# A change to a kernel

A Trainium2 kernel in Tile for eight cores. Each change is traced through the code before it is run; then its result is given, and at the end why.

## The inputs

From the reference program:

~~~python
kernel_name = 'mk_vit_tower_d1_tok_img768_r4_71fe2c'
~~~

The reference program's inputs, by name, type and shape, before any split over the cores:

~~~text
x: bfloat16 [16, 3, 128, 128]
L0_tok_patch_w: bfloat16 [192, 3, 16, 16]
L0_tok_patch_b: bfloat16 [192]
L0_tok_ln_g: bfloat16 [192]
L0_tok_ln_b: bfloat16 [192]
L0_tok_qkv_w: bfloat16 [192, 576]
L0_tok_qkv_b: bfloat16 [576]
L0_tok_proj_w: bfloat16 [192, 192]
L0_tok_proj_b: bfloat16 [192]
L0_tok_ff1_w: bfloat16 [192, 768]
L0_tok_ff1_b: bfloat16 [768]
L0_tok_ff2_w: bfloat16 [768, 192]
L0_tok_ff2_b: bfloat16 [192]
L0_attn_w_in: bfloat16 [576, 192]
L0_attn_w_out: bfloat16 [192, 192]
L0_ffn_w_fc: bfloat16 [768, 192]
L0_ffn_b_fc: bfloat16 [768]
L0_ffn_w_proj: bfloat16 [192, 768]
L0_ffn_b_proj: bfloat16 [192]
L0_ffn_alpha_e: bfloat16 [3]
L0_ffn_alpha_r: bfloat16 [3]
~~~

## The kernel

This version passes the check below. Parts that the changes do not touch are left out, as marked.

~~~python
import numpy as np
from concourse import mybir
import concourse.bass as bass
F32 = mybir.dt.float32
BF = mybir.dt.bfloat16
F16 = mybir.dt.float16
I16 = mybir.dt.int16
ALU = mybir.AluOpType
ACT = mybir.ActivationFunctionType
AX = mybir.AxisListType
ET = mybir.EngineType
MAGIC = 12582912.0
O16 = 1536.0
D = 192
FF = 768
NLE = "natural_log_exp_and_others"
def input_shard_spec():
    return {"x": (("core_a", "core_b", "hbm"), None, None, None)}
def _tables():
    c = np.zeros((128, D + 6), np.float32)
    pos = np.arange(64, dtype=np.float32)[:, None]
    i = np.arange(D // 2, dtype=np.float32)[None, :]
# ... lines 23 to 53 left out
def kernel(tc, ins, outs):
    nc = tc.nc
    with tc.manual_schedule(engines={ET.PE, ET.Activation, ET.DVE, ET.Pool}):
        _body(tc, nc, ins, outs[0])
def _body(tc, nc, ins, out):
    V, S, P, T, SY = nc.vector, nc.scalar, nc.gpsimd, nc.tensor, nc.sync
# ... lines 60 to 72 left out
    ):
        def sb(shape, dt, name):
            return ap.tile(list(shape), dt, name=name)
        def wt(shape, dt, name):
            return wp.tile(list(shape), dt, name=name)
        def pa(shape, dt=F32):
            return psA.tile(list(shape), dt, name="pa", tag="pa")
        def ph(shape=(128, 512), dt=F32):
            return psH.tile(list(shape), dt, name="hp", tag="hp")
        def pq(shape=(128, 3, 512), dt=F32):
            return psS.tile(list(shape), dt, name="sp", tag="sp")
        def ph2():
            ts = [ph(), ph()]
            return ts, (lambda u: ts[u // 3][:, (u % 3) * 128 : (u % 3) * 128 + 128])
        def flat(t_):
            return t_.rearrange("p a b -> p (a b)")
        def mm(o_, l, r, first, last=True):
            T.matmul(o_, lhsT=l, rhs=r, start=first, stop=last, skip_group_check=True)
        recvs = {}
        for k, n in (("c1", 4), ("c2", 1), ("c3", 1), ("c4", 2), ("c5", 2)):
            recvs[k] = sb([128, 33, n], F32, "recv_" + k)
        recv6 = sb([96, 8, 16], F32, "recv6")
        gath = sb([128, 2, 4, D], BF, "gath")
        idb = wt([128, 128], BF, "idb")
        S.dma_start(out=idb[:], in_=itab[:])
        pw_nat = wt([96, 2, FF], BF, "pw_nat")
        pwin = ins["L0_tok_patch_w"].rearrange("(t p) c h w -> p t (c h w)", p=96)
        for t in range(2):
            SY.dma_start(out=pw_nat[:, t, :], in_=pwin[:, t, :])
        X = wt([96, 16, 128], BF, "X")
# ... lines 103 to 110 left out
        def vec(pre, k):
            return ins["L0_" + pre + k][:].unsqueeze(0)
        def rowload(pre, k):
            nonlocal pos
            n = ins["L0_" + pre + k].shape[0]
            P.dma_start(out=rows[0:1, pos : pos + n], in_=vec(pre, k))
            off[k] = pos
            pos += n
        def row(k, a=0, n=None):
            return rows[0:1, off[k] + a : off[k] + a + n]
        def load(eng, src, shape, name, dt=BF):
            t_ = wt(shape, dt, name)
            eng.dma_start(out=t_[0 : src.shape[0]] if src.shape[0] != shape[0] else t_[:], in_=src)
            return t_
        def wsrc(key, pat, p):
            return ins[key].rearrange(pat, p=p)
        g_t = load(S, ins["L0_tok_ln_g"][:].unsqueeze(0).to_broadcast([128, D]), [128, D], "g_t")
        lb_t = load(S, ins["L0_tok_ln_b"][:].unsqueeze(0).to_broadcast([128, D]), [128, D], "lb_t")
        ct = load(SY, ctab[:], [128, cn.shape[1]], "ct", F32)
        S.preload_act_table_set(NLE)
        ff1w = load(SY, wsrc("L0_tok_ff1_w", "(t p) f -> p t f", 96), [97, 2, FF], "ff1w")
        ff2w = load(SY, wsrc("L0_tok_ff2_w", "(t p) f -> p t f", 128), [128, 6, D], "ff2w")
        qkvw = load(SY, wsrc("L0_tok_qkv_w", "(t p) f -> p t f", 96), [97, 2, 3 * D], "qkvw")
        win = load(SY, wsrc("L0_attn_w_in", "(p t) f -> p t f", 96), [96, 6, D], "win")
        mt = load(SY, mtab[:], [64, mn.shape[1]], "mt")
        bt = load(SY, btab[:], [128, bn.shape[1]], "bt")
        wout = load(SY, wsrc("L0_attn_w_out", "(p t) f -> p t f", 96), [96, 2, D], "wout")
# ... lines 138 to 141 left out
        P.dma_start(out=ff1w[96:97, 1, :], in_=vec("tok_", "ff1_b"))
        rowload("tok_", "ff2_b")
        P.dma_start(out=qkvw[96:97, 1, :], in_=vec("tok_", "qkv_b"))
        rowload("ffn_", "alpha_e")
        rowload("ffn_", "alpha_r")
        P.dma_start(out=projw[96:97, 1, :], in_=vec("tok_", "proj_b"))
# ... lines 148 to 150 left out
        idf = idf_t[:]
# ... lines 152 to 159 left out
        ones = wt([1, 128], BF, "ones")
# ... lines 161 to 177 left out
            xt_tiles[name] = [sb([96, 128], BF, name + "0"), sb([97, 128], BF, name + "1")]
            if name != "zT":
                V.memset(xt_tiles[name][1][96:97, :], 1.0)
        mx = sb([128, 4], F32, "mx")
        V.memset(mx[:], 0.0)
        am4 = sb([128, 2], F32, "am4")
        V.memset(am4[:], 0.0)
        am5 = sb([128, 2], F32, "am5")
        V.memset(am5[:], 0.0)
        dps = psD.tile([128, 512], F32, name="dps")
        def warm(n, cols=512):
            for _ in range(n):
                T.matmul(dps[:, 0:cols], lhsT=dum[:, 0:128], rhs=dum[:, 0:cols], start=True, stop=True, skip_group_check=True)
        def copy_round(o_, src, scale, off_):
            S.activation(o_, src, ACT.Copy, bias=off_, scale=scale)
        def rstd_of(var, n, name):
            p = var.shape[0]
            ln_ = sb([p, n], F32, name + "_l")
            S.activation(ln_[:], var, ACT.Ln, bias=eps[0:p])
            rs = sb([p, n], F32, name + "_rs")
            S.activation(rs[:], ln_[:], ACT.Exp, scale=-0.5)
            return rs
        def ln_stats(src, name):
            st = sb([128, 6], F32, name + "_st")
            V.bn_stats(st[:], src)
            mv = sb([128, 2], F32, name + "_mv")
            V.bn_aggr(mv[:], st[:])
            return mv, rstd_of(mv[:, 1:2], 1, name)
        warm(7)
        pwT = wt([96, 8, D], BF, "pwT")
        pwv = pw_nat[:].rearrange("p t (m s) -> p t m s", s=8)
        xp = pq()[:, 0, 0:D]
        tps = [ph([96, 4, D], BF), ph([96, 4, D], BF)]
        for t in range(2):
            for s_ in range(8):
                T.transpose(tps[s_ // 4][:, s_ % 4, t * 96 : t * 96 + 96], pwv[:, t, :, s_], idb[0:96, 0:96])
            warm(1)
        V.tensor_copy(pwT[:, 0:4, :], tps[0][:])
        S.copy(pwT[:, 4:8, :], tps[1][:])
        warm(1)
        for s_ in range(8):
            mm(xp, X[:, :, s_::16], pwT[:, s_, :], s_ == 0, False)
        mm(xp, ones[:], row("patch_b", 0, D), False)
# ... lines 221 to 226 left out
        x0b = sb([128, D], BF, "x0b")
        V.scalar_tensor_tensor(x0b[:], xg[:], rs[:], bpe[:], ALU.mult, ALU.add)
        def evac2(src, name, split=True):
            o_ = xt_tiles[name]
            V.tensor_copy(o_[0][:], src[0][:])
            (S.copy if split else V.tensor_copy)(o_[1][0:96, :], src[1][:])
            return o_
        def transpose_bf(src, name):
            tp = [pa([96, 128], BF) for t in range(2)]
            for t in range(2):
                T.transpose(tp[t][:], src[:, t * 96 : t * 96 + 96], idb[:])
            return evac2(tp, name)
        def ff_hidden(xT, w1, name):
            ts, at = ph2()
            hT = sb([128, 6, 128], BF, name)
            for f in range(6):
                fs = slice(f * 128, f * 128 + 128)
                for kk in range(2):
                    mm(at(f), w1[0 : 96 + kk, kk, fs], xT[kk][:], f % 3 == 0 and kk == 0, kk == 1)
            for i in range(2):
                S.activation(flat(hT[:, 3 * i : 3 * i + 3, :]), ts[i][:, 0:384], ACT.Gelu_apprx_tanh)
            return hT
        V.tensor_copy(idf, idb[:])
        warm(4)
        x0T = transpose_bf(x0b, "x0T")
        x0 = sb([128, D], F32, "x0")
        V.scalar_tensor_tensor(x0[:], xg[:], rs[:], bpe[:], ALU.mult, ALU.add)
        warm(1)
        h0 = ff_hidden(x0T, ff1w, "h0")
        warm(1)
        S.preload_act_table_set(NLE)
        def colmax(col, p, name):
            ps = pa([128, 128])
            T.transpose(ps[:, 0:p], col.to_broadcast([p, 128]), idf[0:p, 0:p])
            o_ = sb([128, 1], F32, name)
            jk = sb([128, p], F32, name + "_jk")
            V.tensor_scalar(jk[:], ps[:, 0:p], 1.0 / 127.0, 1e-8 / 127.0, ALU.mult, ALU.max, accum_out=o_[:])
            return o_
        ae = row("alpha_e", 0, 3).unsqueeze(2).to_broadcast([1, 3, 3])
        ar = row("alpha_r", 0, 3).unsqueeze(1).to_broadcast([1, 3, 3])
        wcol = [sb([96, 1], F32, f"wcol{i}") for i in range(2)]
        V.tensor_reduce(wcol[0][:], win[:], AX.XY, ALU.max, apply_absolute_value=True)
        for base in (0, 32):
            V.tensor_tensor(arow[:, base : base + 9].rearrange("p (a b) -> p a b", b=3), ae, ar, ALU.mult)
        swi = colmax(wcol[0][:], 96, "swi")
        iwi = sb([128, 1], F32, "iwi")
        V.reciprocal(iwi[:], swi[:])
        wq = sb([96, 6, D], F16, "wq")
        P.tensor_scalar(wq[:], win[:], iwi[0:96], O16, ALU.mult, ALU.add)
        idh = wt([128, 128], F16, "idh")
        P.tensor_copy(idh[:], idb[:])
        yp = [pa([96, 128]) for t in range(2)]
        for t in range(2):
            mm(yp[t][:], row("ff2_b", t * 96, 96), ones[:], True, False)
        for f in range(6):
            for t in range(2):
                mm(yp[t][:], ff2w[:, f, t * 96 : t * 96 + 96], h0[:, f, :], False, f == 5)
        yT = evac2(yp, "yT")
        def headcols(w, t, par):
            return w[:, t, 2 * D : 3 * D].rearrange("p (h r d) -> p h r d", r=2, d=16)[:, :, par, :]
        def qkv_mms(xT, w, biased):
            qk = [ph([96, 2, 128]), ph([96, 2, 128])]
            vp = pa([128, 2, 96])
            kn = [96, 97 if biased else 96]
            for i in (1, 0):
                for t in range(2):
                    for kk in range(2):
                        mm(qk[i][:, t, :], w[0 : kn[kk], kk, i * D + t * 96 : i * D + t * 96 + 96], xT[kk][0 : kn[kk], :],
                           t == 0 and kk == 0, kk == 1)
            for par in range(2):
                for b in range(2):
                    for kk in range(2):
                        mm(vp[64 * par : 64 * par + 64, b, :], xT[kk][0 : kn[kk], b * 64 : b * 64 + 64],
                           headcols(w, kk, par)[0 : kn[kk]], b == 0 and kk == 0, kk == 1)
            return qk[0], qk[1], vp
        def scores(qT, kbd, init=None):
            sp = pq()
            for part in range(2):
                if part == 0 and init is None:
                    continue
                for j in range(3):
                    for t in range(2):
                        for b in range(2):
                            js = slice(32 * j, 32 * j + 32)
                            T.matmul(sp[64 * b : 64 * b + 64, j, t * 128 : t * 128 + 128],
                                     lhsT=init[js, 0:64] if part == 0 else qT[js, t, b * 64 : b * 64 + 64],
                                     rhs=kbd[js, t, b].rearrange("p r k -> p (r k)"),
                                     start=(t == 0 and (part == 0 or init is None)), stop=True, skip_group_check=True)
            return sp
        def av(cp, aT, vbd, first=True, last=True):
            for j in range(3):
                for t in range(2):
                    for b in range(2):
                        hp_ = 3 * t + j
                        T.matmul(cp[t][32 * j : 32 * j + 32, b * 64 : b * 64 + 64],
                                 lhsT=vbd[:, b, hp_ * 32 : hp_ * 32 + 32],
                                 rhs=aT(2 * j + t, b),
                                 start=(first and b == 0), stop=last, skip_group_check=True)
        def vview(t_, par):
            return t_[64 * par : 64 * par + 64].rearrange("p b (h r d) -> p b h r d", r=2, d=16)[:, :, :, par, :]
# ... lines 327 to 335 left out
            V.tensor_scalar(kb1v[:, :, par, :], kv4, m01[par], None, ALU.mult)
        for par in range(2):
            S.copy(vview(vbd1, par), vp[64 * par : 64 * par + 64].rearrange("p b (h d) -> p b h d", d=16))
        warm(1)
        sp1 = scores(qT1, kb1)
        for j in range(3):
            for t in range(2):
# ... lines 343 to 346 left out
        acol = wt([64, 1], F32, "acol")
        V.tensor_copy(acol[:], acp[:])
        nm1 = sb([128, 12], BF, "nm1")
        V.tensor_reduce(nm1[:].rearrange("p (j u) -> p j u", u=4), sp1[:, :, 0:256].rearrange("p j (u k) -> p j u k", k=64), AX.X, ALU.max)
        wqT = wt([96, 2, 3 * D], BF, "wqT")
        def wq_half(kk):
            tp = ph([96, 6, 96], F16)
            for t in range(6):
                T.transpose(tp[:, t, :], wq[:, t, kk * 96 : kk * 96 + 96], idh[0:96, 0:96])
            copy_round(wqT[:, kk, :].rearrange("p (e t) -> p t e", t=6), tp[:], 1.0, -O16)
        wq_half(0)
        warm(1)
        nmp = pa([12, 128], BF)
        T.transpose(nmp[:], nm1[:], idb[:])
        nmT = sb([12, 128], BF, "nmT")
# ... lines 362 to 373 left out
        mo = wt([64, FF], BF, "mo")
# ... lines 375 to 389 left out
        def w0_mask(ps, g):
            for i in range(2):
                mm(ps[:, i * D : i * D + D], mo6[:, 2 * g + i, :], mt[:, 0:D], i == 0, True)
                mm(ps[:, 384 + i : 385 + i], mo6[:, 2 * g + i, :], ones64[:], False, True)
        def w0_mul(ps, g):
            gs = slice(2 * g, 2 * g + 2)
            V.tensor_tensor(w0m[:, gs, 0:D], wfc[:, gs, :], ps[:, 0:384].rearrange("p (a b) -> p a b", a=2), ALU.mult)
            V.tensor_tensor(w0m[:, gs, D], bfc[:, gs], ps[:, 384:386], ALU.mult)
        def w1_mask(ps, t, hh):
            mm(ps[0:96, 0:384], mt[:, t * 96 : t * 96 + 96], mo[:, hh * 384 : hh * 384 + 384], True)
        def w1_mul(ps, t, hh):
            hs = slice(hh * 384, hh * 384 + 384)
            V.tensor_tensor(w1m[:, t, hs], wpr[:, t, hs], ps[0:96, 0:384], ALU.mult)
        w0T = wt([97, 2, FF], BF, "w0T")
        def w0_T(tp, t):
            n = 96 + t
            for f in range(6):
                T.transpose(tp[0:n, f, :], w0m[:, f, t * 96 : t * 96 + n], idb[:])
            S.copy(w0T[0:n, t, :].rearrange("p (e t) -> p t e", t=6), tp[0:n])
        w1T = wt([128, 6, D], BF, "w1T")
        def w1_T(tp, g):
            for f3 in range(3):
                f = g * 3 + f3
                for t in range(2):
                    T.transpose(tp[:, f3, t * 96 : t * 96 + 96], w1m[:, t, f * 128 : f * 128 + 128], idb[0:96, 0:96])
            S.copy(w1T[:, g * 3 : g * 3 + 3, :], tp[:])
        warm(2)
        c1T = xt_tiles["c1T"]
        for t in range(2):
            V.tensor_tensor(c1T[t][0:96, :], cp1[t][:], rd1[:, t, :], ALU.mult)
        xt_ = [pa([96, 128]) for t in range(2)]
        for t in range(2):
            mm(xt_[t][:], idb[0:96, 0:96], x0T[t][0:96, :], True, False)
            for kk in range(2):
                mm(xt_[t][:], projw[0 : 96 + kk, kk, t * 96 : t * 96 + 96], c1T[kk][:], False, kk == 1)
        ps3 = pq()
        for g in range(3):
            w0_mask(ps3[:, g], g)
        x1T = evac2(xt_, "x1T", split=False)
        for g in range(3):
            w0_mul(ps3[:, g], g)
        h1 = ff_hidden(x1T, ff1w, "h1")
        S.preload_act_table_set(NLE)
        x1p = pa([128, D])
        for kk in range(2):
            mm(x1p[:], c1T[kk][:], projw[0 : 96 + kk, kk, :], kk == 0, kk == 1)
        swo = colmax(wcol[1][:], 96, "swo")
        iwo = sb([128, 1], F32, "iwo")
        V.reciprocal(iwo[:], swo[:])
        x1 = sb([128, D], F32, "x1")
        V.tensor_tensor(x1[:], x1p[:], x0[:], ALU.add)
        wo = sb([96, 2, D], F16, "wo")
        P.tensor_scalar(wo[:], wout[:], iwo[0:96], O16, ALU.mult, ALU.add)
        x2p = pa([128, D])
        mm(x2p[:], ones[:], row("ff2_b", 0, D), True, False)
        for f in range(6):
            mm(x2p[:], h1[:, f, :], ff2w[:, f, :], False, f == 5)
        wq_half(1)
        ps3 = pq()
        w1_mask(ps3[:, 0], 0, 0)
        w1_mask(ps3[:, 1], 1, 0)
        x2 = sb([128, D], F32, "x2")
        V.tensor_tensor(x2[:], x2p[:], x1[:], ALU.add)
        b1s = wt([1, D], BF, "b1s")
        bufs = [r[:] for r in recvs.values()] + [recv6[:], gath[:]]
        with tc.collective(replica_groups=[list(range(8))], shared_outs=bufs, sems=8) as cc:
            sems = list(cc.sems)
            def quad(cols, dst):
                n = dst.shape[1]
                V.tensor_reduce(dst, cols.unsqueeze(2).to_broadcast([128, n, 32]), AX.X, ALU.max, apply_transpose=True)
            def send(q, key):
                rv, n = recvs[key], q.shape[1]
                sem = sems.pop(0)
                src = q[0::32].unsqueeze(1).to_broadcast([4, 128, n])
                inc = cc.remote_dma_broadcast_einops(rv[:, 0:32, :].rearrange("p (r a) n -> p r a n", a=4), src,
                                                     remote_sem=sem, repeat="R a p n -> S p R a n")
                g_ = sb([128, n if key == "c1" else 1], F32, key + "_g")
                waited = []
                def recv(cols=(0,)):
                    if not waited:
                        cc.wait_inc(sem, inc, acquire=[rv[:]])
                    waited.append(1)
                    for i in cols:
                        src = rv[:, :, i] if key == "c1" else rv[:].rearrange("p x n -> p (x n)")
                        jk = sb([128, src.shape[1]], F32, f"{key}_jk{i}")
                        V.tensor_scalar(jk[:], src, 1.0 / 127.0, -1e30, ALU.mult, ALU.max, accum_out=g_[:, i : i + 1])
                    return g_
                return recv
            def inv(g_, key):
                iv = sb([128, g_.shape[1]], F32, key + "_iv")
                V.reciprocal(iv[:], g_[:])
                return g_, iv
            def i16(t_):
                v = t_.bitcast(I16)
                if len(v.shape) == 2:
                    return v.rearrange("p (d z) -> p d z", z=2)[:, :, 0]
                return v.rearrange("p n (d z) -> p n d z", z=2)[:, :, :, 0]
            sv = sb([128, 4], F32, "sv")
            V.memset(sv[:, 0:1], 1.0)
            V.tensor_copy(sv[:, 1:4], swi[:].to_broadcast([128, 3]))
            fl1 = sb([128, 4], F32, "fl1")
            V.reciprocal(fl1[:], sv[:])
            V.tensor_scalar_mul(recvs["c1"][:, 32, :], fl1[:], 1e-8)
            mv2, rs2 = ln_stats(x2[:], "ln2")
            w1_mul(ps3[:, 0], 0, 0)
            warm(3)
            zb = sb([128, D], BF, "zb")
            V.tensor_scalar(zb[:], x2[:], mv2[:, 0:1], rs2[:], ALU.subtract, ALU.mult)
# ... lines 498 to 506 left out
            q1 = sb([128, 4], F32, "q1")
            quad(mx[:], q1[:])
            rcv = send(q1[:], "c1")
            w1_mul(ps3[:, 1], 1, 0)
            woT = wt([96, 2, D], F16, "woT")
            tp = pa([96, 2, 2, 96], F16)
            for kk in range(2):
                for t in range(2):
                    T.transpose(tp[:, kk, t, :], wo[:, t, kk * 96 : kk * 96 + 96], idh[0:96, 0:96])
            copy_round(woT[:].rearrange("p k (e t) -> p k t e", t=2), tp[:], 1.0, -O16)
            warm(6)
            g1 = rcv((1, 2))
            i1 = sb([128, 4], F32, "i1")
            V.reciprocal(i1[:, 1:3], g1[:, 1:3])
            tq = sb([96, 2, 128], F16, "tq")
# ... lines 522 to 528 left out
                V.tensor_scalar(kb2v[:, :, par, :], tkv, -O16, m01[par], ALU.add, ALU.mult)
            warm(2)
            sp2 = scores(tq, kb2, init=cneg)
            rcv((3, 0))
            i1b = sb([128, 4], F32, "i1b")
            V.reciprocal(i1b[:], g1[:])
            s4p = g1
            s4 = sb([128, 4], F32, "s4")
            V.tensor_tensor(s4[:], s4p[:], sv[:], ALU.mult)
            sqk = sb([128, 1], F32, "sqk")
            V.tensor_scalar(sqk[:], s4[:, 1:2], s4[:, 2:3], 0.25, ALU.mult, ALU.mult)
            fl2 = sb([128, 1], F32, "fl2")
            V.reciprocal(fl2[:], sqk[:])
            V.tensor_scalar_mul(recvs["c2"][:, 32, :], fl2[:], 1e-8)
            tv = sb([128, 2, 96], F16, "tv")
            copy_round(tv[:], vp[:], i1b[:, 3:4], O16)
            am = sb([128, 1], F32, "am")
            V.tensor_reduce(am[:], sp2[:, :, 0:256], AX.XY, ALU.max, apply_absolute_value=True)
            q2 = sb([128, 1], F32, "q2")
            quad(am[:], q2[:])
            rcv = send(q2[:], "c2")
            for par in range(2):
                copy_round(vview(vbd2, par), tv[64 * par : 64 * par + 64].rearrange("p b (h d) -> p b h d", d=16), 1.0, -O16)
            w0_T(ph([97, 6, 128], BF), 0)
            warm(3)
            w0_T(ph([97, 6, 128], BF), 1)
            warm(4)
            nm2 = sb([128, 12], F32, "nm2")
            V.tensor_reduce(nm2[:].rearrange("p (j u) -> p j u", u=4), sp2[:, :, 0:256].rearrange("p j (u k) -> p j u k", k=64), AX.X, ALU.max, negate=True)
            g2, i2 = inv(rcv(), "c2")
            cm = sb([128, 12], F32, "cm")
            V.tensor_scalar(cm[:], nm2[:], i2[:], MAGIC, ALU.mult, ALU.add)
            se = sb([128, 1], F32, "se")
# ... lines 562 to 574 left out
            am3 = sb([128, 1], F32, "am3")
            V.tensor_reduce(am3[:], s2[:], AX.X, ALU.min, negate=True)
            q3 = sb([128, 1], F32, "q3")
            V.memset(recvs["c3"][:, 32, :], -1e8)
            quad(am3[:], q3[:])
            rcv = send(q3[:], "c3")
            r2 = sb([128, 12], F32, "r2")
            V.reciprocal(r2[:], s2[:])
            p2 = [sb([128, 4, 64], F32, f"p2{j}") for j in range(3)]
            warm(4)
            cp2 = [pa([96, 128]) for t in range(2)]
            av(cp2, lambda u, b: cneg_b[:, 0:64], vbd2, True, False)
            pTs, pT = ph2()
            for j in (2, 0, 1):
                js = slice(4 * j, 4 * j + 4)
                (P if j == 2 else V).tensor_tensor(p2[j][:], e2[:, js, :], r2[:, js].unsqueeze(2).to_broadcast([128, 4, 64]), ALU.mult)
            for j in range(3):
                for t in range(2):
                    T.transpose(pT(2 * j + t), flat(p2[j][:, 2 * t : 2 * t + 2, :]), idf)
            warm(1)
            g3 = rcv()
            i3 = sb([128, 1], F32, "i3")
            V.tensor_scalar_mul(i3[:], g3[:], -127.0 * 127.0)
            aT2 = [sb([128, 3, 128], BF, f"aT2{i}") for i in range(2)]
            copy_round(flat(aT2[0][:]), pTs[0][:, 0:384], i3[:], 128.0)
            V.tensor_scalar(flat(aT2[1][:]), pTs[1][:, 0:384], i3[:], 128.0, ALU.mult, ALU.add)
            av(cp2, lambda u, b: aT2[u // 3][:, u % 3, b * 64 : b * 64 + 64], vbd2, False, True)
            sa = sb([128, 1], F32, "sa")
            V.reciprocal(sa[:], i3[:])
            sav = sb([128, 1], F32, "sav")
            V.tensor_tensor(sav[:], sa[:], s4[:, 3:4], ALU.mult)
            fl4 = sb([128, 1], F32, "fl4")
            V.reciprocal(fl4[:], sav[:])
            V.tensor_scalar_mul(recvs["c4"][:, 32, :], fl4[:].to_broadcast([128, 2]), 1e-8)
            for t in range(2):
                V.tensor_reduce(am4[0:96, t : t + 1], cp2[t][:], AX.X, ALU.max, apply_absolute_value=True)
            q4 = sb([128, 2], F32, "q4")
            quad(am4[:], q4[:])
            rcv = send(q4[:], "c4")
            yq = [ph([96, 128]) for t in range(2)]
            for t in range(2):
                for kk in range(2):
                    mm(yq[t][:], woT[:, kk, t * 96 : t * 96 + 96], cneg[0:96, :], kk == 0, False)
            ps3 = pq()
            for t in range(2):
                w1_mask(ps3[:, t], t, 1)
            mm(ps3[0:1, 2, 0:D], mo[:, 0:1], mt[:, 0:D], True)
            warm(3)
            zh = sb([128, D], F16, "zh")
            V.tensor_scalar(zh[:], z[:], i1b[:, 0:1], O16, ALU.mult, ALU.add)
            w1_mul(ps3[:, 0], 0, 1)
            g4, i4 = inv(rcv(), "c4")
            cq = [sb([96, 128], F16, f"cq{t}") for t in range(2)]
            V.tensor_scalar(cq[0][:], cp2[0][:], i4[0:96], O16, ALU.mult, ALU.add)
            copy_round(cq[1][:], cp2[1][:], i4[0:96], O16)
# ... lines 630 to 632 left out
            scw = sb([128, 1], F32, "scw")
            V.scalar_tensor_tensor(scw[:], g4[:], sav[:], swo[:], ALU.mult, ALU.mult)
            fl5 = sb([128, 1], F32, "fl5")
            V.reciprocal(fl5[:], scw[:])
            V.tensor_scalar_mul(recvs["c5"][:, 32, :], fl5[:].to_broadcast([128, 2]), 1e-8)
            for t in range(2):
                V.tensor_reduce(am5[0:96, t : t + 1], yq[t][:], AX.X, ALU.max, apply_absolute_value=True)
            q5 = sb([128, 2], F32, "q5")
# ... lines 641 to 644 left out
            for t in range(2):
                T.transpose(ztp[:, t, :], zh[:, t * 96 : t * 96 + 96], idh[:])
            w1_T(pa([128, 3, D], BF), 0)
            warm(5)
            V.tensor_scalar(zs[:], ztp[:], -O16, s4[0:96, 0:1], ALU.add, ALU.mult)
            g5, i5 = inv(rcv(), "c5")
            ty = [sb([96, 128], F32, f"ty{t}") for t in range(2)]
            V.tensor_scalar(ty[0][:], yq[0][:], i5[0:96], MAGIC, ALU.mult, ALU.add)
            copy_round(ty[1][:], yq[1][:], i5[0:96], MAGIC)
            sy = sb([128, 1], F32, "sy")
            V.tensor_tensor(sy[:], g5[:], scw[:], ALU.mult)
            r = sb([96, 2, 128], F32, "r")
            st6 = sb([96, 2, 8], F32, "st6")
            for t in range(2):
# ... lines 659 to 662 left out
            V.tensor_reduce(st6[:, :, 7], r[:], AX.X, ALU.min, negate=True)
            sem = sems.pop(0)
            inc = cc.remote_dma_broadcast_einops(recv6[:], st6[:].rearrange("p t s -> p (t s)"), remote_sem=sem, repeat="R p f -> S p R f")
            w1_mul(ps3[:, 1], 1, 1)
            V.tensor_tensor(b1s[:], ps3[0:1, 2, 0:D], row("b_proj", 0, D), ALU.mult)
            warm(4)
            cc.wait_inc(sem, inc, acquire=[recv6[:]])
            rv6 = recv6[:].rearrange("p r (t s) -> p r t s", s=8)
            mv6 = sb([96, 2, 2], F32, "mv6")
# ... lines 672 to 682 left out
            V.tensor_tensor(dm[:], dd[:], rs6[:], ALU.mult)
            dx = sb([96, 1], F32, "dx")
            V.tensor_reduce(dx[:], dm[:], AX.X, ALU.max)
            s6 = colmax(dx[:], 96, "s6")
            rn = sb([96, 2, 128], F32, "rn")
            for t in range(2):
                V.tensor_scalar(rn[:, t], r[:, t], mv6[:, t, 0:1], rs6[:, t : t + 1], ALU.subtract, ALU.mult)
            i6 = sb([128, 1], F32, "i6")
            V.reciprocal(i6[:], s6[:])
            q6 = sb([96, 2, 128], F16, "q6")
            V.tensor_scalar(q6[:], rn[:], i6[0:96], O16, ALU.mult, ALU.add)
            so6 = sb([128, 1], F32, "so6")
            S.mul(so6[:], s6[:], -O16)
            x2o = sb([128, D], F32, "x2o")
            S.activation(x2o[:], x2[:], ACT.Identity, bias=so6[:])
            warm(2)
            qtp = pa([128, D], F16)
            for t in range(2):
                T.transpose(qtp[:, t * 96 : t * 96 + 96], q6[:, t, :], idh[0:96, 0:96])
            w1_T(pa([128, 3, D], BF), 1)
            x3 = sb([128, D], F32, "x3")
            V.scalar_tensor_tensor(x3[:], qtp[:], s6[:], x2o[:], ALU.mult, ALU.add)
            mv3, rs3 = ln_stats(x3[:], "ln3")
            S.preload_act_table(ACT.Gelu_apprx_tanh)
            z3 = sb([128, D], BF, "z3")
            V.tensor_scalar(z3[:], x3[:], mv3[:, 0:1], rs3[:], ALU.subtract, ALU.mult)
            warm(4)
            z3T = transpose_bf(z3, "z3T")
            warm(1)
            h3 = ff_hidden(z3T, w0T, "h3")
            op = pa([128, D])
# ... lines 714 to 727 left out
~~~

## The check

Each version is built for the chip and then run in the instruction-level simulator with its race detector on. The run must end, and the outputs must be finite and agree with the reference within bounds. A version can fail by a data race, a semaphore race, a deadlock, NaN or inf, wrong values, a read of memory that it has not written, or a refusal by the build. The simulator fills memory that was never written with NaN and refuses most reads of bytes that still belong to an earlier tile. Tile gives a tile its slot at its first write; tiles of one tag take their slots in the order in which the code first writes them, while other ready work may be reordered; a deadlock over slots is found when the kernel is built.

## Change 1, to the kernel above

~~~diff
--- before.py
+++ after.py
@@ -90,11 +90,12 @@
             T.matmul(o_, lhsT=l, rhs=r, start=first, stop=last, skip_group_check=True)
         recvs = {}
         for k, n in (("c1", 4), ("c2", 1), ("c3", 1), ("c4", 2), ("c5", 2)):
-            recvs[k] = sb([128, 33, n], F32, "recv_" + k)
+            recvs[k] = sb([128, 32, n], F32, "recv_" + k)
         recv6 = sb([96, 8, 16], F32, "recv6")
         gath = sb([128, 2, 4, D], BF, "gath")
         idb = wt([128, 128], BF, "idb")
         S.dma_start(out=idb[:], in_=itab[:])
+        S.preload_act_table_set(NLE)
         pw_nat = wt([96, 2, FF], BF, "pw_nat")
         pwin = ins["L0_tok_patch_w"].rearrange("(t p) c h w -> p t (c h w)", p=96)
         for t in range(2):
@@ -124,10 +125,9 @@
             return t_
         def wsrc(key, pat, p):
             return ins[key].rearrange(pat, p=p)
-        g_t = load(S, ins["L0_tok_ln_g"][:].unsqueeze(0).to_broadcast([128, D]), [128, D], "g_t")
-        lb_t = load(S, ins["L0_tok_ln_b"][:].unsqueeze(0).to_broadcast([128, D]), [128, D], "lb_t")
+        g_t = load(SY, ins["L0_tok_ln_g"][:].unsqueeze(0).to_broadcast([128, D]), [128, D], "g_t")
+        lb_t = load(SY, ins["L0_tok_ln_b"][:].unsqueeze(0).to_broadcast([128, D]), [128, D], "lb_t")
         ct = load(SY, ctab[:], [128, cn.shape[1]], "ct", F32)
-        S.preload_act_table_set(NLE)
         ff1w = load(SY, wsrc("L0_tok_ff1_w", "(t p) f -> p t f", 96), [97, 2, FF], "ff1w")
         ff2w = load(SY, wsrc("L0_tok_ff2_w", "(t p) f -> p t f", 128), [128, 6, D], "ff2w")
         qkvw = load(SY, wsrc("L0_tok_qkv_w", "(t p) f -> p t f", 96), [97, 2, 3 * D], "qkvw")
@@ -178,6 +178,8 @@
             xt_tiles[name] = [sb([96, 128], BF, name + "0"), sb([97, 128], BF, name + "1")]
             if name != "zT":
                 V.memset(xt_tiles[name][1][96:97, :], 1.0)
+        nbig = wt([128, 1], F32, "nbig")
+        V.memset(nbig[:], -1e30)
         mx = sb([128, 4], F32, "mx")
         V.memset(mx[:], 0.0)
         am4 = sb([128, 2], F32, "am4")
@@ -203,18 +205,22 @@
             mv = sb([128, 2], F32, name + "_mv")
             V.bn_aggr(mv[:], st[:])
             return mv, rstd_of(mv[:, 1:2], 1, name)
-        warm(7)
+        warm(6)
         pwT = wt([96, 8, D], BF, "pwT")
-        pwv = pw_nat[:].rearrange("p t (m s) -> p t m s", s=8)
+        pws = [wt([96, 8, 96], BF, f"pws{t}") for t in range(2)]
+        pwv = pw_nat[:].rearrange("p t (m s) -> p t s m", s=8)
+        V.tensor_copy(pws[0][:], pwv[:, 0])
+        S.copy(pws[1][:], pwv[:, 1])
         xp = pq()[:, 0, 0:D]
-        tps = [ph([96, 4, D], BF), ph([96, 4, D], BF)]
-        for t in range(2):
-            for s_ in range(8):
-                T.transpose(tps[s_ // 4][:, s_ % 4, t * 96 : t * 96 + 96], pwv[:, t, :, s_], idb[0:96, 0:96])
-            warm(1)
+        tps = [ph([96, 4, D], BF), ph([96, 2, D], BF), pa([96, 2, D], BF)]
+        for s_ in range(8):
+            tp, si = (tps[0], s_) if s_ < 4 else (tps[s_ // 2 - 1], s_ % 2)
+            for t in range(2):
+                T.transpose(tp[:, si, t * 96 : t * 96 + 96], pws[t][:, s_, :], idb[0:96, 0:96])
         V.tensor_copy(pwT[:, 0:4, :], tps[0][:])
-        S.copy(pwT[:, 4:8, :], tps[1][:])
-        warm(1)
+        S.copy(pwT[:, 4:6, :], tps[1][:])
+        V.tensor_copy(pwT[:, 6:8, :], tps[2][:])
+        warm(2)
         for s_ in range(8):
             mm(xp, X[:, :, s_::16], pwT[:, s_, :], s_ == 0, False)
         mm(xp, ones[:], row("patch_b", 0, D), False)
@@ -231,11 +237,11 @@
             V.tensor_copy(o_[0][:], src[0][:])
             (S.copy if split else V.tensor_copy)(o_[1][0:96, :], src[1][:])
             return o_
-        def transpose_bf(src, name):
+        def transpose_bf(src, name, split=True):
             tp = [pa([96, 128], BF) for t in range(2)]
             for t in range(2):
                 T.transpose(tp[t][:], src[:, t * 96 : t * 96 + 96], idb[:])
-            return evac2(tp, name)
+            return evac2(tp, name, split)
         def ff_hidden(xT, w1, name):
             ts, at = ph2()
             hT = sb([128, 6, 128], BF, name)
@@ -248,15 +254,16 @@
             return hT
         V.tensor_copy(idf, idb[:])
         warm(4)
-        x0T = transpose_bf(x0b, "x0T")
+        x0T = transpose_bf(x0b, "x0T", False)
         x0 = sb([128, D], F32, "x0")
         V.scalar_tensor_tensor(x0[:], xg[:], rs[:], bpe[:], ALU.mult, ALU.add)
         warm(1)
         h0 = ff_hidden(x0T, ff1w, "h0")
         warm(1)
         S.preload_act_table_set(NLE)
+        cmx = ph
         def colmax(col, p, name):
-            ps = pa([128, 128])
+            ps = cmx()[:, 0:128]
             T.transpose(ps[:, 0:p], col.to_broadcast([p, 128]), idf[0:p, 0:p])
             o_ = sb([128, 1], F32, name)
             jk = sb([128, p], F32, name + "_jk")
@@ -268,6 +275,13 @@
         V.tensor_reduce(wcol[0][:], win[:], AX.XY, ALU.max, apply_absolute_value=True)
         for base in (0, 32):
             V.tensor_tensor(arow[:, base : base + 9].rearrange("p (a b) -> p a b", b=3), ae, ar, ALU.mult)
+        yp = [pa([96, 128]) for t in range(2)]
+        for t in range(2):
+            mm(yp[t][:], row("ff2_b", t * 96, 96), ones[:], True, False)
+        for f in range(6):
+            for t in range(2):
+                mm(yp[t][:], ff2w[:, f, t * 96 : t * 96 + 96], h0[:, f, :], False, f == 5)
+        yT = evac2(yp, "yT")
         swi = colmax(wcol[0][:], 96, "swi")
         iwi = sb([128, 1], F32, "iwi")
         V.reciprocal(iwi[:], swi[:])
@@ -275,13 +289,12 @@
         P.tensor_scalar(wq[:], win[:], iwi[0:96], O16, ALU.mult, ALU.add)
         idh = wt([128, 128], F16, "idh")
         P.tensor_copy(idh[:], idb[:])
-        yp = [pa([96, 128]) for t in range(2)]
-        for t in range(2):
-            mm(yp[t][:], row("ff2_b", t * 96, 96), ones[:], True, False)
-        for f in range(6):
-            for t in range(2):
-                mm(yp[t][:], ff2w[:, f, t * 96 : t * 96 + 96], h0[:, f, :], False, f == 5)
-        yT = evac2(yp, "yT")
+        sv = sb([128, 4], F32, "sv")
+        V.memset(sv[:, 0:1], 1.0)
+        V.tensor_copy(sv[:, 1:4], swi[:].to_broadcast([128, 3]))
+        fl1 = sb([128, 4], F32, "fl1")
+        V.reciprocal(fl1[:], sv[:])
+        V.tensor_scalar_mul(fl1[:], fl1[:], 1e-8 / 127.0)
         def headcols(w, t, par):
             return w[:, t, 2 * D : 3 * D].rearrange("p (h r d) -> p h r d", r=2, d=16)[:, :, par, :]
         def qkv_mms(xT, w, biased):
@@ -336,7 +349,6 @@
             V.tensor_scalar(kb1v[:, :, par, :], kv4, m01[par], None, ALU.mult)
         for par in range(2):
             S.copy(vview(vbd1, par), vp[64 * par : 64 * par + 64].rearrange("p b (h d) -> p b h d", d=16))
-        warm(1)
         sp1 = scores(qT1, kb1)
         for j in range(3):
             for t in range(2):
@@ -347,7 +359,8 @@
         acol = wt([64, 1], F32, "acol")
         V.tensor_copy(acol[:], acp[:])
         nm1 = sb([128, 12], BF, "nm1")
-        V.tensor_reduce(nm1[:].rearrange("p (j u) -> p j u", u=4), sp1[:, :, 0:256].rearrange("p j (u k) -> p j u k", k=64), AX.X, ALU.max)
+        for j in range(3):
+            V.tensor_reduce(nm1[:, 4 * j : 4 * j + 4], sp1[:, j, 0:256].rearrange("p (u k) -> p u k", k=64), AX.X, ALU.max)
         wqT = wt([96, 2, 3 * D], BF, "wqT")
         def wq_half(kk):
             tp = ph([96, 6, 96], F16)
@@ -355,7 +368,6 @@
                 T.transpose(tp[:, t, :], wq[:, t, kk * 96 : kk * 96 + 96], idh[0:96, 0:96])
             copy_round(wqT[:, kk, :].rearrange("p (e t) -> p t e", t=6), tp[:], 1.0, -O16)
         wq_half(0)
-        warm(1)
         nmp = pa([12, 128], BF)
         T.transpose(nmp[:], nm1[:], idb[:])
         nmT = sb([12, 128], BF, "nmT")
@@ -413,7 +425,9 @@
                 for t in range(2):
                     T.transpose(tp[:, f3, t * 96 : t * 96 + 96], w1m[:, t, f * 128 : f * 128 + 128], idb[0:96, 0:96])
             S.copy(w1T[:, g * 3 : g * 3 + 3, :], tp[:])
-        warm(2)
+        ps3 = pq()
+        for g in range(3):
+            w0_mask(ps3[:, g], g)
         c1T = xt_tiles["c1T"]
         for t in range(2):
             V.tensor_tensor(c1T[t][0:96, :], cp1[t][:], rd1[:, t, :], ALU.mult)
@@ -422,34 +436,25 @@
             mm(xt_[t][:], idb[0:96, 0:96], x0T[t][0:96, :], True, False)
             for kk in range(2):
                 mm(xt_[t][:], projw[0 : 96 + kk, kk, t * 96 : t * 96 + 96], c1T[kk][:], False, kk == 1)
-        ps3 = pq()
-        for g in range(3):
-            w0_mask(ps3[:, g], g)
         x1T = evac2(xt_, "x1T", split=False)
-        for g in range(3):
-            w0_mul(ps3[:, g], g)
+        warm(1)
         h1 = ff_hidden(x1T, ff1w, "h1")
         S.preload_act_table_set(NLE)
         x1p = pa([128, D])
         for kk in range(2):
             mm(x1p[:], c1T[kk][:], projw[0 : 96 + kk, kk, :], kk == 0, kk == 1)
-        swo = colmax(wcol[1][:], 96, "swo")
-        iwo = sb([128, 1], F32, "iwo")
-        V.reciprocal(iwo[:], swo[:])
         x1 = sb([128, D], F32, "x1")
         V.tensor_tensor(x1[:], x1p[:], x0[:], ALU.add)
-        wo = sb([96, 2, D], F16, "wo")
-        P.tensor_scalar(wo[:], wout[:], iwo[0:96], O16, ALU.mult, ALU.add)
+        for g in range(2):
+            w0_mul(ps3[:, g], g)
         x2p = pa([128, D])
         mm(x2p[:], ones[:], row("ff2_b", 0, D), True, False)
         for f in range(6):
             mm(x2p[:], h1[:, f, :], ff2w[:, f, :], False, f == 5)
         wq_half(1)
-        ps3 = pq()
-        w1_mask(ps3[:, 0], 0, 0)
-        w1_mask(ps3[:, 1], 1, 0)
         x2 = sb([128, D], F32, "x2")
         V.tensor_tensor(x2[:], x2p[:], x1[:], ALU.add)
+        swo = colmax(wcol[1][:], 96, "swo")
         b1s = wt([1, D], BF, "b1s")
         bufs = [r[:] for r in recvs.values()] + [recv6[:], gath[:]]
         with tc.collective(replica_groups=[list(range(8))], shared_outs=bufs, sems=8) as cc:
@@ -461,18 +466,18 @@
                 rv, n = recvs[key], q.shape[1]
                 sem = sems.pop(0)
                 src = q[0::32].unsqueeze(1).to_broadcast([4, 128, n])
-                inc = cc.remote_dma_broadcast_einops(rv[:, 0:32, :].rearrange("p (r a) n -> p r a n", a=4), src,
+                inc = cc.remote_dma_broadcast_einops(rv[:].rearrange("p (r a) n -> p r a n", a=4), src,
                                                      remote_sem=sem, repeat="R a p n -> S p R a n")
                 g_ = sb([128, n if key == "c1" else 1], F32, key + "_g")
                 waited = []
-                def recv(cols=(0,)):
+                def recv(floor, cols=(0,)):
                     if not waited:
                         cc.wait_inc(sem, inc, acquire=[rv[:]])
                     waited.append(1)
                     for i in cols:
                         src = rv[:, :, i] if key == "c1" else rv[:].rearrange("p x n -> p (x n)")
                         jk = sb([128, src.shape[1]], F32, f"{key}_jk{i}")
-                        V.tensor_scalar(jk[:], src, 1.0 / 127.0, -1e30, ALU.mult, ALU.max, accum_out=g_[:, i : i + 1])
+                        V.tensor_scalar(jk[:], src, 1.0 / 127.0, floor[:, i : i + 1], ALU.mult, ALU.max, accum_out=g_[:, i : i + 1])
                     return g_
                 return recv
             def inv(g_, key):
@@ -484,14 +489,11 @@
                 if len(v.shape) == 2:
                     return v.rearrange("p (d z) -> p d z", z=2)[:, :, 0]
                 return v.rearrange("p n (d z) -> p n d z", z=2)[:, :, :, 0]
-            sv = sb([128, 4], F32, "sv")
-            V.memset(sv[:, 0:1], 1.0)
-            V.tensor_copy(sv[:, 1:4], swi[:].to_broadcast([128, 3]))
-            fl1 = sb([128, 4], F32, "fl1")
-            V.reciprocal(fl1[:], sv[:])
-            V.tensor_scalar_mul(recvs["c1"][:, 32, :], fl1[:], 1e-8)
             mv2, rs2 = ln_stats(x2[:], "ln2")
-            w1_mul(ps3[:, 0], 0, 0)
+            w0_mul(ps3[:, 2], 2)
+            ps3 = pq()
+            w1_mask(ps3[:, 0], 0, 0)
+            w1_mask(ps3[:, 1], 1, 0)
             warm(3)
             zb = sb([128, D], BF, "zb")
             V.tensor_scalar(zb[:], x2[:], mv2[:, 0:1], rs2[:], ALU.subtract, ALU.mult)
@@ -507,7 +509,11 @@
             q1 = sb([128, 4], F32, "q1")
             quad(mx[:], q1[:])
             rcv = send(q1[:], "c1")
-            w1_mul(ps3[:, 1], 1, 0)
+            iwo = sb([128, 1], F32, "iwo")
+            V.reciprocal(iwo[:], swo[:])
+            w1_mul(ps3[:, 0], 0, 0)
+            wo = sb([96, 2, D], F16, "wo")
+            copy_round(wo[:], wout[:], iwo[0:96], O16)
             woT = wt([96, 2, D], F16, "woT")
             tp = pa([96, 2, 2, 96], F16)
             for kk in range(2):
@@ -515,7 +521,7 @@
                     T.transpose(tp[:, kk, t, :], wo[:, t, kk * 96 : kk * 96 + 96], idh[0:96, 0:96])
             copy_round(woT[:].rearrange("p k (e t) -> p k t e", t=2), tp[:], 1.0, -O16)
             warm(6)
-            g1 = rcv((1, 2))
+            g1 = rcv(fl1, (1, 2))
             i1 = sb([128, 4], F32, "i1")
             V.reciprocal(i1[:, 1:3], g1[:, 1:3])
             tq = sb([96, 2, 128], F16, "tq")
@@ -529,17 +535,10 @@
                 V.tensor_scalar(kb2v[:, :, par, :], tkv, -O16, m01[par], ALU.add, ALU.mult)
             warm(2)
             sp2 = scores(tq, kb2, init=cneg)
-            rcv((3, 0))
+            rcv(fl1, (3, 0))
             i1b = sb([128, 4], F32, "i1b")
             V.reciprocal(i1b[:], g1[:])
             s4p = g1
-            s4 = sb([128, 4], F32, "s4")
-            V.tensor_tensor(s4[:], s4p[:], sv[:], ALU.mult)
-            sqk = sb([128, 1], F32, "sqk")
-            V.tensor_scalar(sqk[:], s4[:, 1:2], s4[:, 2:3], 0.25, ALU.mult, ALU.mult)
-            fl2 = sb([128, 1], F32, "fl2")
-            V.reciprocal(fl2[:], sqk[:])
-            V.tensor_scalar_mul(recvs["c2"][:, 32, :], fl2[:], 1e-8)
             tv = sb([128, 2, 96], F16, "tv")
             copy_round(tv[:], vp[:], i1b[:, 3:4], O16)
             am = sb([128, 1], F32, "am")
@@ -547,6 +546,13 @@
             q2 = sb([128, 1], F32, "q2")
             quad(am[:], q2[:])
             rcv = send(q2[:], "c2")
+            s4 = sb([128, 4], F32, "s4")
+            V.tensor_tensor(s4[:], s4p[:], sv[:], ALU.mult)
+            sqk = sb([128, 1], F32, "sqk")
+            V.tensor_scalar(sqk[:], s4[:, 1:2], s4[:, 2:3], 0.25, ALU.mult, ALU.mult)
+            fl2 = sb([128, 1], F32, "fl2")
+            V.reciprocal(fl2[:], sqk[:])
+            V.tensor_scalar_mul(fl2[:], fl2[:], 1e-8 / 127.0)
             for par in range(2):
                 copy_round(vview(vbd2, par), tv[64 * par : 64 * par + 64].rearrange("p b (h d) -> p b h d", d=16), 1.0, -O16)
             w0_T(ph([97, 6, 128], BF), 0)
@@ -555,7 +561,7 @@
             warm(4)
             nm2 = sb([128, 12], F32, "nm2")
             V.tensor_reduce(nm2[:].rearrange("p (j u) -> p j u", u=4), sp2[:, :, 0:256].rearrange("p j (u k) -> p j u k", k=64), AX.X, ALU.max, negate=True)
-            g2, i2 = inv(rcv(), "c2")
+            g2, i2 = inv(rcv(fl2), "c2")
             cm = sb([128, 12], F32, "cm")
             V.tensor_scalar(cm[:], nm2[:], i2[:], MAGIC, ALU.mult, ALU.add)
             se = sb([128, 1], F32, "se")
@@ -575,55 +581,54 @@
             am3 = sb([128, 1], F32, "am3")
             V.tensor_reduce(am3[:], s2[:], AX.X, ALU.min, negate=True)
             q3 = sb([128, 1], F32, "q3")
-            V.memset(recvs["c3"][:, 32, :], -1e8)
             quad(am3[:], q3[:])
             rcv = send(q3[:], "c3")
             r2 = sb([128, 12], F32, "r2")
             V.reciprocal(r2[:], s2[:])
-            p2 = [sb([128, 4, 64], F32, f"p2{j}") for j in range(3)]
+            p2 = [sb([128, 4, 64], F16, f"p2{j}") for j in range(3)]
             warm(4)
+            ps3 = pq()
+            for t in range(2):
+                w1_mask(ps3[:, t], t, 1)
+            mm(ps3[0:1, 2, 0:D], mo[:, 0:1], mt[:, 0:D], True)
             cp2 = [pa([96, 128]) for t in range(2)]
             av(cp2, lambda u, b: cneg_b[:, 0:64], vbd2, True, False)
-            pTs, pT = ph2()
+            pTs = [ph([128, 512], F16), ph([128, 512], F16)]
+            pT = lambda u: pTs[u // 3][:, (u % 3) * 128 : (u % 3) * 128 + 128]
             for j in (2, 0, 1):
                 js = slice(4 * j, 4 * j + 4)
                 (P if j == 2 else V).tensor_tensor(p2[j][:], e2[:, js, :], r2[:, js].unsqueeze(2).to_broadcast([128, 4, 64]), ALU.mult)
             for j in range(3):
                 for t in range(2):
-                    T.transpose(pT(2 * j + t), flat(p2[j][:, 2 * t : 2 * t + 2, :]), idf)
+                    T.transpose(pT(2 * j + t), flat(p2[j][:, 2 * t : 2 * t + 2, :]), idh[:])
             warm(1)
-            g3 = rcv()
+            g3 = rcv(nbig)
             i3 = sb([128, 1], F32, "i3")
             V.tensor_scalar_mul(i3[:], g3[:], -127.0 * 127.0)
             aT2 = [sb([128, 3, 128], BF, f"aT2{i}") for i in range(2)]
             copy_round(flat(aT2[0][:]), pTs[0][:, 0:384], i3[:], 128.0)
             V.tensor_scalar(flat(aT2[1][:]), pTs[1][:, 0:384], i3[:], 128.0, ALU.mult, ALU.add)
             av(cp2, lambda u, b: aT2[u // 3][:, u % 3, b * 64 : b * 64 + 64], vbd2, False, True)
+            for t in range(2):
+                V.tensor_reduce(am4[0:96, t : t + 1], cp2[t][:], AX.X, ALU.max, apply_absolute_value=True)
+            q4 = sb([128, 2], F32, "q4")
+            quad(am4[:], q4[:])
+            rcv = send(q4[:], "c4")
             sa = sb([128, 1], F32, "sa")
             V.reciprocal(sa[:], i3[:])
             sav = sb([128, 1], F32, "sav")
             V.tensor_tensor(sav[:], sa[:], s4[:, 3:4], ALU.mult)
             fl4 = sb([128, 1], F32, "fl4")
             V.reciprocal(fl4[:], sav[:])
-            V.tensor_scalar_mul(recvs["c4"][:, 32, :], fl4[:].to_broadcast([128, 2]), 1e-8)
-            for t in range(2):
-                V.tensor_reduce(am4[0:96, t : t + 1], cp2[t][:], AX.X, ALU.max, apply_absolute_value=True)
-            q4 = sb([128, 2], F32, "q4")
-            quad(am4[:], q4[:])
-            rcv = send(q4[:], "c4")
+            V.tensor_scalar_mul(fl4[:], fl4[:], 1e-8 / 127.0)
             yq = [ph([96, 128]) for t in range(2)]
             for t in range(2):
                 for kk in range(2):
                     mm(yq[t][:], woT[:, kk, t * 96 : t * 96 + 96], cneg[0:96, :], kk == 0, False)
-            ps3 = pq()
-            for t in range(2):
-                w1_mask(ps3[:, t], t, 1)
-            mm(ps3[0:1, 2, 0:D], mo[:, 0:1], mt[:, 0:D], True)
             warm(3)
             zh = sb([128, D], F16, "zh")
             V.tensor_scalar(zh[:], z[:], i1b[:, 0:1], O16, ALU.mult, ALU.add)
-            w1_mul(ps3[:, 0], 0, 1)
-            g4, i4 = inv(rcv(), "c4")
+            g4, i4 = inv(rcv(fl4), "c4")
             cq = [sb([96, 128], F16, f"cq{t}") for t in range(2)]
             V.tensor_scalar(cq[0][:], cp2[0][:], i4[0:96], O16, ALU.mult, ALU.add)
             copy_round(cq[1][:], cp2[1][:], i4[0:96], O16)
@@ -634,7 +639,7 @@
             V.scalar_tensor_tensor(scw[:], g4[:], sav[:], swo[:], ALU.mult, ALU.mult)
             fl5 = sb([128, 1], F32, "fl5")
             V.reciprocal(fl5[:], scw[:])
-            V.tensor_scalar_mul(recvs["c5"][:, 32, :], fl5[:].to_broadcast([128, 2]), 1e-8)
+            V.tensor_scalar_mul(fl5[:], fl5[:], 1e-8 / 127.0)
             for t in range(2):
                 V.tensor_reduce(am5[0:96, t : t + 1], yq[t][:], AX.X, ALU.max, apply_absolute_value=True)
             q5 = sb([128, 2], F32, "q5")
@@ -645,14 +650,14 @@
             for t in range(2):
                 T.transpose(ztp[:, t, :], zh[:, t * 96 : t * 96 + 96], idh[:])
             w1_T(pa([128, 3, D], BF), 0)
-            warm(5)
+            warm(4)
             V.tensor_scalar(zs[:], ztp[:], -O16, s4[0:96, 0:1], ALU.add, ALU.mult)
-            g5, i5 = inv(rcv(), "c5")
+            g5, i5 = inv(rcv(fl5), "c5")
             ty = [sb([96, 128], F32, f"ty{t}") for t in range(2)]
+            sy = sb([128, 1], F32, "sy")
+            V.tensor_tensor(sy[:], g5[:], scw[:], ALU.mult)
             V.tensor_scalar(ty[0][:], yq[0][:], i5[0:96], MAGIC, ALU.mult, ALU.add)
             copy_round(ty[1][:], yq[1][:], i5[0:96], MAGIC)
-            sy = sb([128, 1], F32, "sy")
-            V.tensor_tensor(sy[:], g5[:], scw[:], ALU.mult)
             r = sb([96, 2, 128], F32, "r")
             st6 = sb([96, 2, 8], F32, "st6")
             for t in range(2):
@@ -663,7 +668,7 @@
             V.tensor_reduce(st6[:, :, 7], r[:], AX.X, ALU.min, negate=True)
             sem = sems.pop(0)
             inc = cc.remote_dma_broadcast_einops(recv6[:], st6[:].rearrange("p t s -> p (t s)"), remote_sem=sem, repeat="R p f -> S p R f")
-            w1_mul(ps3[:, 1], 1, 1)
+            w1_mul(ps3[:, 0], 0, 1)
             V.tensor_tensor(b1s[:], ps3[0:1, 2, 0:D], row("b_proj", 0, D), ALU.mult)
             warm(4)
             cc.wait_inc(sem, inc, acquire=[recv6[:]])
@@ -683,14 +688,15 @@
             V.tensor_tensor(dm[:], dd[:], rs6[:], ALU.mult)
             dx = sb([96, 1], F32, "dx")
             V.tensor_reduce(dx[:], dm[:], AX.X, ALU.max)
+            rn = [sb([96, 128], F32, f"rn{t}") for t in range(2)]
+            for t in range(2):
+                (P if t else V).tensor_scalar(rn[t][:], r[:, t], mv6[:, t, 0:1], rs6[:, t : t + 1], ALU.subtract, ALU.mult)
             s6 = colmax(dx[:], 96, "s6")
-            rn = sb([96, 2, 128], F32, "rn")
-            for t in range(2):
-                V.tensor_scalar(rn[:, t], r[:, t], mv6[:, t, 0:1], rs6[:, t : t + 1], ALU.subtract, ALU.mult)
             i6 = sb([128, 1], F32, "i6")
             V.reciprocal(i6[:], s6[:])
             q6 = sb([96, 2, 128], F16, "q6")
-            V.tensor_scalar(q6[:], rn[:], i6[0:96], O16, ALU.mult, ALU.add)
+            for t in range(2):
+                V.tensor_scalar(q6[:, t], rn[t][:], i6[0:96], O16, ALU.mult, ALU.add)
             so6 = sb([128, 1], F32, "so6")
             S.mul(so6[:], s6[:], -O16)
             x2o = sb([128, D], F32, "x2o")
@@ -699,15 +705,16 @@
             qtp = pa([128, D], F16)
             for t in range(2):
                 T.transpose(qtp[:, t * 96 : t * 96 + 96], q6[:, t, :], idh[0:96, 0:96])
-            w1_T(pa([128, 3, D], BF), 1)
             x3 = sb([128, D], F32, "x3")
             V.scalar_tensor_tensor(x3[:], qtp[:], s6[:], x2o[:], ALU.mult, ALU.add)
+            w1_T(pa([128, 3, D], BF), 1)
             mv3, rs3 = ln_stats(x3[:], "ln3")
             S.preload_act_table(ACT.Gelu_apprx_tanh)
             z3 = sb([128, D], BF, "z3")
+            w1_mul(ps3[:, 1], 1, 1)
             V.tensor_scalar(z3[:], x3[:], mv3[:, 0:1], rs3[:], ALU.subtract, ALU.mult)
             warm(4)
-            z3T = transpose_bf(z3, "z3T")
+            z3T = transpose_bf(z3, "z3T", False)
             warm(1)
             h3 = ff_hidden(z3T, w0T, "h3")
             op = pa([128, D])
~~~

### Trace

1. Hunks, in order.
- recv tiles go from 33 to 32 slots. The NLE preload moves up. `g_t` and `lb_t` move to the SY queue.
- A new `nbig` tile holds -1e30. A new pair `pws` holds de-interleaved patch weights. `tps` becomes three PSUM tiles (tags hp, hp, pa).
- `transpose_bf` gets `split`. `colmax` takes its PSUM from tag hp. `yp`/`yT` and `sv`/`fl1` move earlier. `nm1` is split into three reductions.
- The `w0_mask` block moves before `c1T`, and the three `w0_mul` calls move later. `swo` moves, and `wo` goes from Pool to Activation.
- `recv` takes a `floor` operand. The w1 mask, mul and transpose calls are rearranged. `p2` and `pTs` become F16. `am4`/c4 is sent earlier.
- `rn` is split over two engines. `w1_T(..., 1)` moves after `x3`, and `w1_mul(ps3[:, 1], 1, 1)` moves after the Gelu preload.

2. Receive buffers. `rv[:].rearrange("p (r a) n -> p r a n", a=4)` on 32 slots gives r=8, a=4, so all 32 slots are filled by eight cores. The earlier local slot 32 was a floor, and it now enters as the pointer scalar in `floor[:, i : i + 1]`. Does each floor exist before its read? `fl1` is [128,4] and is scaled near `sv`, long before `rcv(fl1, (1, 2))`. `fl2` is scaled after send c2 and before `rcv(fl2)`. `nbig` is memset early. `fl4` and `fl5` precede their calls, with column 0 only. Scale: before, 1e-8·fl/127 entered the max through the multiply; now 1e-8/127 is in `fl` itself. The values match. A [P,1] pointer scalar beside an immediate is legal on VectorE.

3. Patch weights. `pwv` is now "p t s m", so `pws[t][:, s_, :]` is 96×96 and contiguous. For s_=0..3 tile `tps[0]` is used; s_=4,5 gives index 4//2-1 = 1; s_=6,7 gives index 2. The slot `s_ % 2` is 0,1,0,1. The copies cover 0:4, 4:6 and 6:8, so all eight planes of `pwT` are written.

4. PSUM tag sp. In written order: `xp`, `sp1`, `ps3` for w0, `ps3` for w1 half 0, `sp2`, `ps3` for w1 half 1. Could a later one starve? `w0_mul(ps3[:, 2], 2)` comes before the rebinding `ps3 = pq()`, so the name still means the w0 tile. The half-0 tile's printed reader, `w1_mul(ps3[:, 0], 0, 0)`, precedes `sp2 = scores(...)`. The last reads of `sp1` and `sp2` partly sit in omitted lines. Nothing printed forms a cycle.

5. PSUM tags pa and hp. `yp` is evacuated to `yT` before later pa tiles. `colmax` now takes one hp tile per call; `h0`'s two hp tiles are read by the Gelu activations before `swi`. For `swo`, `wq_half(1)`'s tile is read by its `copy_round`. For `s6`, `yq` has been read by the `ty` lines. No printed wait runs backward.

6. Operands. `copy_round(wo[:], wout[:], iwo[0:96], O16)` is an SBUF activation with a per-partition scale and an immediate bias, as with `cq[1]`. Pool's `rn[1]` reads only SBUF, so the Trainium skill's rule that GpSimd cannot touch PSUM holds. The F16 `p2` is transposed with the F16 `idh` into F16 PSUM tiles of [128,512], 1 KiB, within a bank.

7. `w1m` half 0. Who writes it? `w1_mul(ps, t, hh)` writes `w1m[:, t, hh*384 : hh*384+384]`. Before the change the four calls were (0,0), (1,0), (0,1), (1,1). Afterwards the added or kept calls are `w1_mul(ps3[:, 0], 0, 0)` after send c1, `w1_mul(ps3[:, 0], 0, 1)` after the st6 send, and `w1_mul(ps3[:, 1], 1, 1)` after the Gelu preload. The line `w1_mul(ps3[:, 1], 1, 0)` is removed, and no added line replaces it. Could an elided hunk hold it? The hunk offsets agree: hunk -484,14 +489,11 leaves +2 and the next is -507 +509; the following ones run 515→521, 529→535, 547→546, 555→561, 575→581, 634→639, each consistent with the preceding lengths. So no hidden line is added.

8. Reader of that region. `w1_T(pa([128, 3, D], BF), 0)` runs f3=0..2, giving f=0,1,2, and for each t=0,1 transposes `w1m[:, t, f * 128 : f * 128 + 128]`. At t=1 the columns are 0:128, 128:256 and 256:384 of plane 1, exactly the (1,0) block. The first trip f3=0, t=0 reads the written (0,0) block; the second, f3=0, t=1, reads plane 1 with no printed writer. The mask for it is computed by `w1_mask(ps3[:, 1], 1, 0)` but never read afterwards.

9. Reader of half 1. `w1_T(pa([128, 3, D], BF), 1)` reads f=3,4,5, columns 384:768 of both planes. The (0,1) writer comes earlier, after the st6 send. The (1,1) writer is now written in the code after `w1_T(..., 1)`: the order is `x3`, then `w1_T(..., 1)`, then `ln_stats`, preload, `z3`, then `w1_mul(ps3[:, 1], 1, 1)`. A dependency tracker following program order sees a read and then a write, so the transpose cannot wait for the product. This is a second read ahead of its only writer, on columns 384:768 of plane 1.

10. Could `w1m` have been filled beforehand? Its allocation lies in omitted lines. Were it an alias of `wpr` or memset, the result would be finite but unmasked or zero weights. The printed code names `w1m` and `wpr` as separate operands, with `w1_mul` as the sole printed writer, and four calls exactly tiled it before.

11. Other moved lines. `s4`, `sqk` and `fl2` come after send c2, and `am` does not use them. `am4` moves ahead of `sa`, and c4 does not need `sav`; `scw` comes after both. `sy` uses `g5` and `scw`, both present. `b1s` reads `ps3[0:1, 2]` of the half-1 tile, written by `mm(ps3[0:1, 2, 0:D], ...)`. All close.

12. Weighing. The first fault met is the transpose in `w1_T(..., 0)` reading plane 1, columns 0:384, whose product call was dropped. `w1_T(..., 1)` then reads a block before its product. Both hold on every schedule, because the first block has no writer and the second's only writer comes after its read in program order, which the dependencies follow. No earlier printed line shows a deadlock or an illegal operand. The forecast is a read of unwritten bytes; the unlikely alternatives are NaN being reported as such, or wrong values if the omitted allocation fills the tile.

Verdict before the run: it reads memory that it has not written, or goes out of bounds (chance of passing: 3 in 100).

### Result

The version produced NaN or inf.

~~~text
concourse.bass_interp.WorkerFailure: Worker process crashed during simulation: 1 (exit code 1), 2 (exit code 1), 3 (exit code 1), 4 (exit code 1), 5 (exit code 1), 6 (exit code 1), 7 (exit code 1), 8 (exit code 1)
Worker 1 raised bass_rust.NonfiniteError: pa_854 has 36864 nan elements, 50%
(The other workers' errors are in this exception's `raised`, and on stderr.)
~~~

## Trying a fix

Steps 7 and 8 found it: `pa_854` matches `w1_T(pa([128, 3, D], BF), 0)`, 128·3·192 = 73728 elements, whose t=1 half is the 36864 NaNs. The patch restores `w1_mul(ps3[:, 1], 1, 0)`. Step 9's slip would come next, so `w1_T(..., 1)` moves below the (1,1) product.

~~~diff
--- before.py
+++ after.py
@@ -513,4 +513,5 @@
             V.reciprocal(iwo[:], swo[:])
             w1_mul(ps3[:, 0], 0, 0)
+            w1_mul(ps3[:, 1], 1, 0)
             wo = sb([96, 2, D], F16, "wo")
             copy_round(wo[:], wout[:], iwo[0:96], O16)
@@ -708,9 +709,9 @@
             x3 = sb([128, D], F32, "x3")
             V.scalar_tensor_tensor(x3[:], qtp[:], s6[:], x2o[:], ALU.mult, ALU.add)
-            w1_T(pa([128, 3, D], BF), 1)
             mv3, rs3 = ln_stats(x3[:], "ln3")
             S.preload_act_table(ACT.Gelu_apprx_tanh)
             z3 = sb([128, D], BF, "z3")
             w1_mul(ps3[:, 1], 1, 1)
+            w1_T(pa([128, 3, D], BF), 1)
             V.tensor_scalar(z3[:], x3[:], mv3[:, 0:1], rs3[:], ALU.subtract, ALU.mult)
             warm(4)
~~~

All four blocks of `w1m` are now written before their transposes. The (1,0) product reads the half-0 mask before `sp2` can need its slot, and no tile is added. The moved transpose keeps its place between `qtp` and the `z3T` tiles in tag pa, and its copy precedes the Gelu of `h3`, so no wait turns backward. What remains is a hidden second fault, such as rounding in the F16 `p2` or a left-out line. Chance of passing: 85 in 100.

The patched version passed the check.

The run confirms that the two edits together are enough; neither was tested alone, and the patched version was not run on a chip. The patch cures the fault: every `w1m` block is multiplied before its transpose. It takes back only the deletion of the (1,0) product. The group-1 transposes now wait for the (1,1) product, an order that the data require. The F16 `p2` and the hidden lines, named as risks, brought no failure.

## Why change 1 failed

The rule comes from the code: each (plane, half) block of `w1m` has to be multiplied ahead of its transpose in program order, since dependencies follow that order and a later write cannot feed an earlier read. Before the change four `w1_mul` calls tiled the buffer, each ahead of its `w1_T`.

On a chip the harm is real (not run): `w1T` would take whatever stale bytes lie in that SBUF. The final use of `w1T` is left out.

The trace in hindsight. The forecast named the right cause but not the form in which it was reported. Steps 7 and 8 decided it, by listing the `w1_mul` blocks and finding (1,0) without a writer.

Step 12 is false in "the unlikely alternatives are NaN being reported as such": the unwritten bytes surfaced as NaN, which is how the simulator fills memory that was never written.

Step 9's second fault is true in the code. The patched version orders (1,1) before `w1_T(..., 1)`, but no run isolated it.

Step 2 is false for c3 in "The values match": before, slot 32 held -1e8 and entered the max as -1e8/127, while `nbig` now enters as -1e30. This has no part in the failure, and the patched version passed with it.

The result settles step 10's doubt: nothing had filled that block. Steps 4 and 5 rested partly on left-out lines; the failing version reached the simulator, so the build found no slot deadlock in it.

To carry over. When a change moves the calls that fill a buffer block by block, list the (plane, half) blocks before and after, and check that each block still has a writer ahead of its first read.
